# Dropping semaphore waits that other waits appear to imply, in the unrolled edge-pair pipeline (column fetch, window and pre-activation matmuls, ring accumulation)

A Trainium2 kernel in raw Bass, reviewed for correctness before it was run.

## The reference

~~~python
import numpy as np
import jax
import jax.numpy as jnp
def _softmax(x, axis=-1):
    return jax.nn.softmax(x, axis=axis)
def _gelu(x):
    return jax.nn.gelu(x, approximate=True)
def _silu(x):
    return jax.nn.silu(x)
def _sigmoid(x):
    return jax.nn.sigmoid(x)
def _layernorm(x, axis=-1, eps=1e-05):
    m = jnp.mean(x, axis=axis, keepdims=True)
    v = jnp.var(x, axis=axis, keepdims=True)
    return (x - m) / jnp.sqrt(v + eps)
def _scatter_add(tgt, idx, src, axis=0):
    return tgt.at[idx].add(src)
def _segment_sum(src, seg, n):
    return jax.ops.segment_sum(src, seg, n)
kernel_name = 'mk_gnn_resnorm_d1_gnn_r8_6c7342'
def setup_inputs(seed: int=0):
    np.random.seed(seed)
    _w = jnp.asarray
    def _rec_inputs():
        import jax
        import jax.numpy as jnp
        _gk = jax.random.key(seed)
        x = -0.0005121 + 1.001 * jax.random.normal(jax.random.fold_in(_gk, 1), (12500, 64), jnp.float32)
        _s = jax.random.randint(jax.random.fold_in(_gk, 2), (100000,), 0, 12500, jnp.int32)
        _d = jax.random.randint(jax.random.fold_in(_gk, 3), (100000,), 0, 12500, jnp.int32)
        _loop = jnp.arange(12500, dtype=jnp.int32)
        src = jnp.concatenate([_s, _d, _loop])
        dst = jnp.concatenate([_d, _s, _loop])
        _o = jnp.argsort(dst, stable=True)
        src = src[_o]
        dst = dst[_o]
        edge_attr_32 = 0.000216709 + 1.00012 * jax.random.normal(jax.random.fold_in(_gk, 12), (212500, 32), jnp.float32)
        return (x, src, dst, edge_attr_32)
    x, src, dst, edge_attr_32 = _rec_inputs()
    def _L0_gnn_setup():
        import jax, jax.numpy as jnp
        import numpy as np
        N_NODES = 6250
        N_EDGES = 100000
        D_NODE = 64
        D_EDGE = 32
        D_HID = 128
        def _mlp(x, W1, b1, W2, b2):
            return jax.nn.relu(x @ W1 + b1) @ W2 + b2
        key = jax.random.key(seed)
        ks = jax.random.split(key, 12)
        inp = {'nodes': jax.random.normal(ks[0], (N_NODES, D_NODE), dtype=jnp.float32), 'row': jax.random.randint(ks[1], (N_EDGES,), 0, N_NODES, dtype=jnp.int32), 'col': jax.random.randint(ks[2], (N_EDGES,), 0, N_NODES, dtype=jnp.int32), 'edge_features': jax.random.normal(ks[3], (N_EDGES, D_EDGE), dtype=jnp.float32)}
        d_in_msg = 2 * D_NODE + D_EDGE
        inp['mW1'] = jax.random.normal(ks[4], (d_in_msg, D_HID), dtype=jnp.float32) / np.sqrt(d_in_msg)
        inp['mb1'] = jnp.zeros((D_HID,), dtype=jnp.float32)
        inp['mW2'] = jax.random.normal(ks[5], (D_HID, D_NODE), dtype=jnp.float32) / np.sqrt(D_HID)
        inp['mb2'] = jnp.zeros((D_NODE,), dtype=jnp.float32)
        d_in_upd = 2 * D_NODE
        inp['uW1'] = jax.random.normal(ks[6], (d_in_upd, D_HID), dtype=jnp.float32) / np.sqrt(d_in_upd)
        inp['ub1'] = jnp.zeros((D_HID,), dtype=jnp.float32)
        inp['uW2'] = jax.random.normal(ks[7], (D_HID, D_NODE), dtype=jnp.float32) / np.sqrt(D_HID)
        inp['ub2'] = jnp.zeros((D_NODE,), dtype=jnp.float32)
        return inp
    _L0_gnn_all = _L0_gnn_setup()
    _L0_gnn_in = {k: v for k, v in _L0_gnn_all.items() if k in ('mW1', 'mb1', 'mW2', 'mb2', 'uW1', 'ub1', 'uW2', 'ub2')}
    del _L0_gnn_all
    return {'x': x, 'src': src, 'dst': dst, 'edge_attr_32': edge_attr_32, 'L0_gnn_mW1': _L0_gnn_in['mW1'], 'L0_gnn_mb1': _L0_gnn_in['mb1'], 'L0_gnn_mW2': _L0_gnn_in['mW2'], 'L0_gnn_mb2': _L0_gnn_in['mb2'], 'L0_gnn_uW1': _L0_gnn_in['uW1'], 'L0_gnn_ub1': _L0_gnn_in['ub1'], 'L0_gnn_uW2': _L0_gnn_in['uW2'], 'L0_gnn_ub2': _L0_gnn_in['ub2']}
def reference(x, src, dst, edge_attr_32, L0_gnn_mW1, L0_gnn_mb1, L0_gnn_mW2, L0_gnn_mb2, L0_gnn_uW1, L0_gnn_ub1, L0_gnn_uW2, L0_gnn_ub2):
    import jax
    import jax.numpy as jnp
    def _L0_gnn_ref(nodes, row, col, edge_features, mW1, mb1, mW2, mb2, uW1, ub1, uW2, ub2):
        import jax, jax.numpy as jnp
        import numpy as np
        N_NODES = 6250
        N_EDGES = 100000
        D_NODE = 64
        D_EDGE = 32
        D_HID = 128
        def _mlp(x, W1, b1, W2, b2):
            return jax.nn.relu(x @ W1 + b1) @ W2 + b2
        msg_in = jnp.concatenate([nodes[row], nodes[col], edge_features], axis=-1)
        messages = _mlp(msg_in, mW1, mb1, mW2, mb2)
        aggregated = jax.ops.segment_sum(messages, col, num_segments=nodes.shape[0])
        upd_in = jnp.concatenate([nodes, aggregated], axis=-1)
        return _mlp(upd_in, uW1, ub1, uW2, ub2)
    x = _layernorm(x + _L0_gnn_ref(x, src, dst, edge_attr_32, L0_gnn_mW1, L0_gnn_mb1, L0_gnn_mW2, L0_gnn_mb2, L0_gnn_uW1, L0_gnn_ub1, L0_gnn_uW2, L0_gnn_ub2), axis=-1)
    return x
_drawn_inputs = setup_inputs
def setup_inputs(seed=0):
    import zlib
    import numpy as np
    out = dict(_drawn_inputs(seed))
    spreads = {'L0_gnn_mb1': (0.0, 0.1),
     'L0_gnn_mb2': (0.0, 0.1),
     'L0_gnn_ub1': (0.0, 0.437),
     'L0_gnn_ub2': (0.0, 0.358)}
    factors = {}
    for name, (base, spread) in spreads.items():
        noise = np.random.default_rng([zlib.crc32(name.encode()), seed]).standard_normal(out[name].shape)
        drawn = base * np.exp(spread * noise) if base else spread * noise
        out[name] = jnp.asarray(drawn.astype(out[name].dtype))
    for name, factor in factors.items():
        out[name] = (out[name] * factor).astype(out[name].dtype)
    return out
~~~

## The kernel before

This version passed the check below.

Parts that the change does not touch are left out, as marked.

~~~python
from contextlib import ExitStack
from itertools import count as count_up
import concourse.bass as bass
from concourse import mybir
F32 = mybir.dt.float32
I32 = mybir.dt.int32
U8 = mybir.dt.uint8
ALU = mybir.AluOpType
ACT = mybir.ActivationFunctionType
AX_X = mybir.AxisListType.X
P = 128
N, E = 12500, 212500
D, DE, H = 64, 32, 128
EPS = 1e-5
TILES = 4
GE = TILES * P
PT = 2 * TILES
PW = PT * P
NG = -(-E // GE)
PAIRS = -(-E // PW)
SLOTS = 4
ITERS = PAIRS // SLOTS
LAST_PAIR = PAIRS - 1
LAST_COUNT = E - LAST_PAIR * PW
TAIL = LAST_COUNT - GE
ET = -(-E // P)
WIN = P - DE
WMAX = N - WIN
NC = 256
NP = NC // 2
CHUNKS = N // NC
LAST = (N - CHUNKS * NC) // 2
LAG = 6
ENDS = CHUNKS + 1 - (ITERS - LAG)
TURN = 8
RING = TURN * NC
DEG = 96
BLOCKS = CHUNKS + 1
PLACE_MAX = N - 1 + CHUNKS * NC
XZ = (BLOCKS - 1) * 2 * NC + 2 * NC + N - CHUNKS * NC
HIGH = (1 << 14) - NC
NEAR_END = PAIRS - 3
XC = PT * P
XN = N // XC
XLAST = (N - XN * XC) // 4
XL = 2
TABLE = [(q, P if q < XN else XLAST) for q in range(XN + 1)]
RAW = 6
FIRST = RAW + 1
PREP = 3
TWOS = 10
DFIRST = 6 * SLOTS
SI, SR = LAST_PAIR // 3, 3
ZEROS_ACT = (1, 3)
ZEROS_DVE = (0, 2, 4, 5, 6)
Q_FITS = 7
Q_WEIGHTS = 8
Q_DST = 4
Q_PAIRS = 8
X_AFTER = {0: 3, 1: 4, 3: 5, 5: 6}
ONES = 100
UPD, Y, SQUARES, SCALE, STORE, PUT = 0, 1, 2, 3, 4, 5
STAGES = ((UPD,), (Y,), (SQUARES,), (SCALE, PUT))
EARLY = 16
COL_FROM = 11
COL_EVERY = 2
COL_TILE = PT - 1
COL_ACT = 60
COL_LOADS = (12, 16, 12, 12, 8)
COL_DVE = 32
COL_GROUP = 6
DVE_FROM = COL_ACT
assert sum(COL_LOADS) == COL_ACT and all(n % 4 == 0 for n in COL_LOADS)
WORD = 4
COL_MADE = 6
BASE = 16512 + NC * WORD
TAB = (PAIRS + 2) // 2
LAST_ROWS = TILES - 1
LAST_TILES = ((LAST_ROWS, P), (TILES, TAIL))
GR = H + 1
SUM_ROWS = -(-(N + P) // P) * P
# ... lines 82 to 87 left out
def gnn_kernel(nc, x, xT, srcT, dst, dstT, edgeT, mW1, mb1, mW2T, mb2, uW1, ub1, uW2, ub2, out):
    table_src = nc.dram_tensor("table_src", (N, H), F32, kind="Internal").ap()
    table_dst = nc.dram_tensor("table_dst", (N, H), F32, kind="Internal").ap()
    sums_d = nc.dram_tensor("sums_d", (SUM_ROWS, GR), F32, kind="Internal").ap()
    with ExitStack() as ctx:
        def sb(name, shape, dt=F32):
            return ctx.enter_context(nc.sbuf_tensor(name, shape, dt))
        def pb(name, shape):
            return ctx.enter_context(nc.psum_tensor(name, shape, F32))
        def sem(name):
            return ctx.enter_context(nc.semaphore(name))
# ... lines 99 to 268 left out
        block = ctx.enter_context(nc.Block())
        def after(eng, s, value):
            if not isinstance(value, int) or value > 0:
                eng.wait_ge(s, value)
        def let(eng):
            eng.sem_inc(passed, 1)
        def cols(start, count):
# ... lines 276 to 282 left out
        def pair(it, k, back=0):
            it, k = it + (k - back) // SLOTS, (k - back) % SLOTS
            p = it * SLOTS + k
            return None if isinstance(p, int) and not 0 <= p < PAIRS else (p, it, k)
        def is_last(p):
            return isinstance(p, int) and p == LAST_PAIR
        def hot(k, j, m):
            return onehot[0:m, k, j * WIN:(j + 1) * WIN]
        def win(p, k):
            at = 2 * P + (p // 2 * P if isinstance(p, int) and p < PREP else 0)
            return ps_sum[(k + 1) % 2][0:WIN, at:at + P]
        def parts(p):
# ... lines 295 to 299 left out
        def count_of(p):
            return LAST_COUNT if is_last(p) else PW
        def steps_for_pre(p):
            return 0 if isinstance(p, int) and p < 0 else p + 2 if is_raw(p) else p
        def steps_for_sum(p):
            return 0 if isinstance(p, int) and p < 0 else p + 3
        def steps_for_window(p):
            return p - 2
# ... lines 308 to 340 left out
        def is_raw(p):
            return isinstance(p, int) and p < RAW
        def raw(r, j):
            return hid[:, r, j * D:(j + 1) * D] if r < SLOTS else raw_x[:, r - SLOTS, j, :]
# ... lines 345 to 352 left out
        def col_batches(p):
            return sum(has_cols(q) for q in range(COL_FROM, p + 1))
        def col_before(p):
            return next((q for q in range(p - SLOTS, COL_FROM - 1, -SLOTS) if has_cols(q)), None)
        def first_cols(p):
            return has_cols(p) and col_before(p) is None
        def zeroed_before(p):
            return sum(first_cols(q) for q in range(p + 1))
# ... lines 361 to 373 left out
        def column(eng, reg):
            at = eng.snap(reg, donate=True, min_val=BASE, max_val=BASE + PLACE_MAX * WORD, out_of_modulus=WORD)
            return xz[0:D, NC:XZ].bitcast(U8)[:, bass.ds(at - BASE, WORD)].bitcast(F32)
        def copy_batch(eng, copy, k, start, regs):
            for n in range(0, len(regs), COL_GROUP):
                of = [column(eng, reg) for reg in regs[n:n + COL_GROUP]]
                for col in of:
                    eng.lower_ap(col)
                for j, col in enumerate(of):
                    ins = copy(col_x[:, k, start + n + j:start + n + j + 1], col)
            return ins
        def two_columns(eng, first, second):
            def wide(reg, start):
                low = BASE - (NC - start) * WORD
                at = eng.snap(reg, donate=True, min_val=low, max_val=low + PLACE_MAX * WORD, out_of_modulus=WORD)
                return xz[0:D, start:XZ].bitcast(U8)[:, bass.ds(at - low, (NC + 1) * WORD)].bitcast(I32)[:, ::NC]
            return wide(first, NC), wide(second, 0)
        def join_batch(to, start, regs):
            for n in range(0, len(regs), COL_GROUP):
                of = [two_columns(nc.vector, *regs[n + j:n + j + 2]) for j in range(0, len(regs[n:n + COL_GROUP]), 2)]
                for two in of:
                    for col in two:
                        nc.vector.lower_ap(col)
                for j, (first, second) in enumerate(of):
                    at = start + n + 2 * j
                    ins = nc.vector.tensor_tensor(to[:, at:at + 2].bitcast(I32), first, second, ALU.bitwise_or)
            return ins
        def wait_cols(eng, p):
            if p == COL_FROM:
                eng.wait_ge(cols_tabled, 6)
            if col_before(p) is not None:
                eng.wait_ge(pe_steps, steps_for_pre(col_before(p)))
            let(eng)
        def src_by_tile(p, j, m):
            return bass.IndirectOffsetOnAxis(ap=idx_all[0:m, p * PT + j:p * PT + j + 1], axis=0)
        HALVES = (slice(0, DFIRST * PT), slice(DFIRST * PT, NG * TILES))
        def free(c, slot):
            return c - slot if isinstance(c, int) else c
        def all_nodes(eng, node, looped=True):
            for c in range(1 if looped else CHUNKS):
                for k in range(UPD, STORE + 1):
                    node(c, k, NP)
            if looped:
                with eng.Fori(1, CHUNKS) as c:
                    for k in range(UPD, STORE + 1):
                        node(c, k, NP)
            for k in range(UPD, STORE + 1):
                node(CHUNKS, k, LAST)
        def tiles(eng, tile):
            tile(0, P)
            with eng.Fori(1, ET - 1) as t:
                tile(t, P)
            tile(ET - 1, E - (ET - 1) * P)
        def blocks(eng, part):
            part(0, P)
            with eng.Fori(1, N // P) as b:
                part(b, P)
            part(N // P, N % P)
        def stored(eng, phase):
            for k in range(SLOTS):
                eng.wait_ge(rows_stored[phase][k], 16 * sum(q % SLOTS == k for q, _ in TABLE))
        def blocks_of(i):
            return slice(i * XL * XC // NC, min((i + 1) * XL * XC // NC, BLOCKS))
# ... lines 437 to 454 left out
        def _(sp):
# ... lines 456 to 458 left out
            def load_pair(p, it, k):
                count = count_of(p)
                after(sp, pe_steps, steps_for_pre(p - SLOTS))
                sp.dma_start(lhs[WIN:P, k, 0:count], edgeT[:, cols(p * PW, count)]).then_inc(edge_in[k], 16)
                here = dst[cols(p * PW, count)].rearrange("(a n) -> a n", a=1)
                sp.dma_start(dst_t[0:WIN, k, 0:count], here.broadcast_to([WIN, count])).then_inc(dst_b_in[k], 16)
            def load_two(p, it, k):
                count = count_of(p) + count_of(p + 1)
                sp.wait_ge(pe_steps, steps_for_pre(p + 1 - SLOTS))
                to = lhs[WIN:P, k:k + 2, :].rearrange("p s n -> p (s n)")[:, 0:count]
                sp.dma_start(to, edgeT[:, cols(p * PW, count)]).then_inc(edge_two_in[k // 2], 16)
# ... lines 470 to 473 left out
            def load_window(p, it, k):
                if isinstance(p, int) and SLOTS <= p < SLOTS + PREP:
                    sp.wait_ge(first_wins, 1)
                elif not (isinstance(p, int) and p < SLOTS):
                    sp.wait_ge(pe_steps, steps_for_window(p - SLOTS))
                if p < SLOTS:
                    start = sp.value_load(start_i[0:1, cols(p, 1)], min_val=0, max_val=WMAX)
# ... lines 481 to 495 left out
            for q, m in TABLE:
# ... lines 497 to 501 left out
                if q == Q_PAIRS:
                    sp.wait_ge(starts_ready, 1)
                    for p in range(PREP):
                        load_window(p, 0, p)
                    for p in range(PREP):
                        load_pair(p, 0, p)
                    load_window(PREP, 0, PREP)
                    sp.dma_start(idx_all[:, FIRST * PT:EARLY * PT], srcT[:, FIRST * PT:EARLY * PT]).then_inc(idx_rest_in, 16)
            sp.wait_ge(consts, 1)
# ... lines 511 to 517 left out
            def step(it, k):
                if isinstance(it, int) and (it, k) == (0, 1):
                    load_dst(1)
                if (it, k) == (0, 2):
                    sp.dma_start(idx_all[:, EARLY * PT:], srcT[:, EARLY * PT:PAIRS * PT]).then_inc(idx_last_in, 16)
                if pair(it, k, -SLOTS):
                    load_window(*pair(it, k, -SLOTS))
                later = pair(it, k, -PREP)
                if later and later[0] < TWOS:
                    load_pair(*later)
                elif later and later[0] % 2 == 0:
                    load_two(*later)
            with sp.If(fit == 1):
                stored(sp, 0)
                pairs(sp, step, lambda *chunk: None, lambda i: None)
                for i in range(ENDS):
                    sp.wait_ge(out_stored[i], 16 if i else 16 * (ITERS - LAG + 1))
            with sp.Else():
                for p in range(PREP):
                    sp.wait_ge(edge_in[p], 16)
                    sp.wait_ge(dst_b_in[p], 16)
                    sp.wait_ge(win_in[p], 16)
                sp.wait_ge(win_in[PREP], 16)
                sp.wait_ge(idx_rest_in, 16)
                sp.wait_ge(onehot_made, 2)
# ... lines 543 to 547 left out
                def load(t, m):
                    if isinstance(t, int) and t == 0:
                        sp.wait_ge(idx_first_in, 16)
                        for r in range(RAW):
                            sp.wait_ge(raw_got[r], 16 * PT)
                    after(sp, g_put, t * 16)
                    let(sp)
                    sp.dma_start(g_isrc[0:m, :], srcT[0:m, cols(t, 1)], allow_slow_non_contiguous=True).then_inc(g_isrc_in, 16)
                    sp.dma_start(g_idst[0:m, :], dstT[0:m, cols(t, 1)], allow_slow_non_contiguous=True).then_inc(g_idst_in, 16)
# ... lines 557 to 559 left out
                def back(b, m):
                    after(sp, g_turn, b)
                    sp.dma_start(g_old[0:m, :], sums_d[cols(b * P, m), :]).then_inc(g_back, 16)
                blocks(sp, back)
                sp.wait_ge(out_stored[0], 16 * (CHUNKS + 1))
        @block.gpsimd
        def _(pool):
# ... lines 567 to 586 left out
            for r in range(RAW):
                if r > 0:
                    pool.wait_ge(raw_got[r - 1], 16 * PT)
                for j in range(PT):
                    pool.indirect_dma_start(raw(r, j), None, x, src_by_tile(r, j, P)).then_inc(raw_got[r], 16)
            pool.wait_ge(fits_ready, 1)
            fit = pool.value_load(fits[0:1, 0:1], min_val=0, max_val=1)
            stored(pool, 0)
            def step(it, k):
# ... lines 596 to 601 left out
                for n, (j, m) in enumerate(tiles):
                    if n == 1 and p + 1 == EARLY:
                        pool.wait_ge(idx_last_in, 16)
                    if n == len(tiles) - 1 and RAW + SLOTS <= p + 1 < PAIRS:
                        pool.wait_ge(hsum_made, p + 1 - SLOTS + 1)
                    pool.indirect_dma_start(gath[0:m, k, j * H:(j + 1) * H], None, table_src, src_by_tile(p, j, m)).then_inc(gathered[k], 16)
            with pool.If(fit == 1):
                pool.wait_ge(idx_rest_in, 16)
                pairs(pool, step, lambda *chunk: None, lambda i: None)
            with pool.Else():
                stored(pool, 1)
                pool.wait_ge(lhs_made, 2)
                for p in range(PREP):
                    pool.wait_ge(edge_in[p], 16)
                    pool.wait_ge(dst_b_in[p], 16)
                nc.gpsimd.memset(g_less, 1.0).then_inc(memsets, 1)
                pool.wait_ge(memsets, 1)
                nc.gpsimd.affine_select(out=g_less, in_=g_less, compare_op=ALU.is_gt, fill=0.0, base=0,
                                        pattern=[[-1, P]], channel_multiplier=1).then_inc(g_consts, 1)
                nc.gpsimd.iota(g_spare, [[0, 1]], base=N, channel_multiplier=1,
                               allow_small_or_imprecise_dtypes=True).then_inc(g_consts, 1)
                pool.wait_ge(g_cleared, 16)
                def tile(t, m):
                    pool.wait_ge(g_isrc_in, t * 16 + 16)
                    pool.wait_ge(g_idst_in, t * 16 + 16)
                    after(pool, g_put, t * 16)
                    let(pool)
                    for got, table, ix, done in ((g_src, table_src, g_isrc, g_src_got), (g_dst, table_dst, g_idst, g_dst_got),
                                                 (g_old, sums_d, g_idst, g_old_got)):
                        pool.indirect_dma_start(got[0:m, :], None, table,
                                                bass.IndirectOffsetOnAxis(ap=ix[0:m, :], axis=0)).then_inc(done, 16)
                    pool.wait_ge(g_done, t + 1)
                    let(pool)
                    pool.indirect_dma_start(sums_d, bass.IndirectOffsetOnAxis(ap=g_iout[0:m, :], axis=0),
                                            g_new[0:m, :], None).then_inc(g_put, 16)
                tiles(pool, tile)
        @block.tensor
        def _(pe):
            pe.wait_ge(weights_in, 16)
            def window(p, it, k):
                pe.wait_ge(win_in[k], it * 16 + 16)
                pe.wait_ge(edge_w_in, 16)
                if not (isinstance(p, int) and p < PREP):
                    pe.wait_ge(rhs_made, p - 1)
                return nc.tensor.matmul(win(p, k), xwin[:, k, :], w_dst[:, :], start=True, stop=True)
            def turn_raw(p):
                pe.wait_ge(raw_got[p], 16 * PT)
                after(pe, hid_made, p - 1)
                for j in range(PT):
                    mm = nc.tensor.transpose(ps_pre[p % 2][0:D, j * P:(j + 1) * P], raw(p, j), ident[:, :])
                mm.then_inc(raw_turned, 1)
            zeroed = {i: (xdeg_zero_act, n + 1) for n, i in enumerate(ZEROS_ACT)}
            zeroed |= {i: (xdeg_zero_dve, n + 2) for n, i in enumerate(ZEROS_DVE)}
            def make_rows(phase, q, m):
                kk, w = ((P, w_src), (D, w_dst))[phase]
                pe.wait_ge(x_in[q // XL], 16)
                pe.wait_ge(*zeroed[q // XL])
                after(pe, rows_out[phase], q - 1)
                for j in range(PT if m == P else 4):
                    at = spot(q * XC + j // 2 * NC) + j % 2 if m == P else spot(q * XC) + j
                    of = slice(at, at - j % 2 + NC, 2) if m == P else slice(at, at - j + 4 * m, 4)
                    mm = nc.tensor.matmul(ps_pre[q % 2][0:m, j * H:(j + 1) * H], xz[0:kk, of], w[0:kk, :], start=True, stop=True)
                mm.then_inc(rows_made, 1)
            for q, m in TABLE:
                make_rows(0, q, m)
                if q == Q_FITS:
                    pe.wait_ge(bad_made, 2)
                    pe.wait_ge(starts_made, 1)
                    nc.tensor.matmul(ps_sum[0][0:1, PAIRS:PAIRS + 1], bad[:, :], ones[0:SI, 0:1], start=True, stop=False)
                    nc.tensor.matmul(ps_sum[0][0:1, PAIRS:PAIRS + 1], bad_x[:, :], ones[0:1, 0:1], start=False, stop=True)
                    nc.tensor.matmul(ps_sum[0][:, 0:SI * SR], ones[0:SI, :], spread[:, :, :].rearrange("p i k -> p (i k)"),
                                     start=True, stop=True)
                    nc.tensor.matmul(ps_sum[0][:, SI * SR:PAIRS], ones[0:1, :], low_x[:, :],
                                     start=True, stop=True).then_inc(bad_summed, 1)
                if q == Q_WEIGHTS:
                    pe.wait_ge(node_w_in, 16 * 7)
                    nc.tensor.matmul(ps_node[:, 0:H], mw2t[:, :], uw1b[:, :], start=True, stop=True)
                    nc.tensor.matmul(ps_node[0:DEG + 1, H:2 * H], mb2c[:, :], uw1b[:, :], start=True, stop=True).then_inc(node_w, 1)
            pe.wait_ge(fits_ready, 1)
            fit = pe.value_load(fits[0:1, 0:1], min_val=0, max_val=1)
            def pre(p, it, k):
                to = ps_pre[k % 2]
                pe.wait_ge(lhs_made, p + 1)
                edges_here(pe, p, it, k)
                pe.wait_ge(rhs_made, p + 1)
                if is_raw(p):
                    pe.wait_ge(raw_copied, p + 1)
                    pe.wait_ge(raw_zero, 1)
                    for j in range(PT):
                        nc.tensor.matmul(to[:, j * H:(j + 1) * H], lhs[:, k, j * P:(j + 1) * P], rhs[:, k, :], start=True, stop=False)
                        mm = nc.tensor.matmul(to[:, j * H:(j + 1) * H], raw_t[:, j * P:(j + 1) * P], w_src[:, :], start=False, stop=True)
                    mm.then_inc(raw_pre, 1)
                    return
                pe.wait_ge(hsum_made, p - 1)
                for j, m in tiles_of(p):
                    by_cols = has_cols(p) and (j == col_tile(p) or j == TILES and is_last(p))
                    mm = nc.tensor.matmul(to[0:m, j * H:(j + 1) * H], lhs[:, k, j * P:j * P + m], rhs[:, k, :], start=True,
                                          stop=not by_cols)
                    if by_cols:
                        if j == col_tile(p):
                            pe.wait_ge(cols_act, col_batches(p) + is_last(p))
                            pe.wait_ge(cols_dve, 2 * col_batches(p))
                        of = col_x[:, k if j == col_tile(p) else PAIRS % SLOTS, 0:m]
                        mm = nc.tensor.matmul(to[0:m, j * H:(j + 1) * H], of, w_src[0:D, :], start=False, stop=True)
                return mm
            def summing(p, it, k):
                bank = ps_sum[k % 2]
                pe.wait_ge(hid_made, p + 1)
                if is_last(p):
                    pe.wait_ge(last_made, len(LAST_TILES))
                pe.wait_ge(onehot_made, p + 1)
                after(pe, added, 2 * (p - 1))
                pe.wait_ge(rhs_made, min(p + SLOTS, PAIRS) if isinstance(p, int) else p + SLOTS)
                for j, m in tiles_of(p):
                    nc.tensor.matmul(bank[:, 0:WIN], hid[0:m, k, j * H:(j + 1) * H], hot(k, j, m),
                                     start=(j == 0), stop=(m == TAIL or j == PT - 1))
                return nc.tensor.matmul(bank[:, P:P + WIN], deg[0:WIN, k:k + 1].broadcast_to([WIN, P]), ident[0:WIN, 0:WIN],
                                        start=True, stop=True)
            def step(it, k):
# ... lines 721 to 730 left out
                if before and is_raw(before[0]):
                    pre(*before)
                if pair(it, k, -1) and not is_raw(pair(it, k, -1)[0]):
                    done = pre(*pair(it, k, -1))
                if pair(it, k, -PREP):
                    done = window(*pair(it, k, -PREP))
                done.then_inc(pe_steps, 1)
            def tail(i):
                if i in (0, 2):
                    summing(*pair(ITERS, 0, 2 - i // 2)).then_inc(pe_steps, 1)
            def node(c, k, m, i=0, general=False):
                bank = ps_ends[i]
                if k == UPD:
                    if general:
                        pe.wait_ge(g_copied, 2 * (N // P + 1))
                    else:
                        done = {CHUNKS - 1: NEAR_END, CHUNKS: PAIRS}[c] if isinstance(c, int) and c >= CHUNKS - 1 else (c + (LAG - 1)) * SLOTS
                        pe.wait_ge(added, 2 * done)
                        if i:
                            pe.wait_ge(hsum_made, PAIRS - 1)
                    after(pe, yout_made, free(c, i))
                    if isinstance(c, int) or not general:
                        pe.wait_ge(node_w_out, 2)
                    at = chunk(c, 2 * m)
                    ring = None if general else cols(c * NC % RING, 2 * m)
                    sums, degs = (xz[:, sums_of(c, 2 * m)], xz[DEG:DEG + 1, at]) if general else (agg[:, ring], deg_sum[:, ring])
                    nc.tensor.matmul(bank[:, 0:2 * m], w_agg[:, :], sums, start=True, stop=False)
                    if not general and c > 0 and c % TURN == 0:
                        over = slice(RING, RING + WIN)
                        nc.tensor.matmul(bank[:, 0:WIN], w_agg[:, :], agg[:, over], start=False, stop=False)
# ... lines 761 to 774 left out
            with pe.If(fit == 1):
                pe.wait_ge(rows_out[0], len(TABLE))
                turn_raw(0)
                pe.wait_ge(w_dst_in, 32)
                for p in range(PREP):
                    mm = window(p, 0, p)
                mm.then_inc(first_wins, 1)
                pairs(pe, step, node, tail)
            with pe.Else():
# ... lines 784 to 795 left out
                def part(b, m):
                    pe.wait_ge(g_back, b * 16 + 16)
                    after(pe, g_copied, 2 * b)
                    nc.tensor.transpose(ps_turn[0][:, 0:m], g_old[0:m, 0:H], ident[0:m, 0:m])
                    nc.tensor.transpose(ps_turn[1][0:DEG + 1, 0:m], g_old[0:m, GR - DEG - 1:GR], ident[0:m, 0:m]).then_inc(g_turn, 1)
# ... lines 801 to 803 left out
        def _(act):
# ... lines 805 to 824 left out
            def copy_window(p, it, k):
                act.wait_ge(first_wins, 1) if isinstance(p, int) and p < PREP else act.wait_ge(pe_steps, steps_for_window(p))
                after(act, added, 2 * (p - SLOTS))
                nc.scalar.copy(rhs[0:WIN, k, :], win(p, k)).then_inc(rhs_made, 1)
# ... lines 829 to 857 left out
            def relu_last(p, it, k):
                act.wait_ge(pe_steps, steps_for_pre(p))
                for j, m in LAST_TILES:
                    at = slice(j * H, (j + 1) * H)
                    nc.scalar.activation(hid[0:m, k, at], ps_pre[k % 2][0:m, at], ACT.Relu).then_inc(last_made, 1)
            def step(it, k):
# ... lines 864 to 884 left out
                if p + 2 == LAST_PAIR:
                    act.wait_ge(pe_steps, steps_for_pre(PAIRS - SLOTS))
                    let(act)
                    held = load_regs(act, PAIRS, 0, TAIL)
# ... lines 889 to 931 left out
        def _(dve):
# ... lines 933 to 953 left out
            for lo, hi, ba in sets:
                link(nc.vector.tensor_scalar(lo, lo, float(WMAX), None, ALU.min))
                link(nc.vector.tensor_tensor(hi, hi, lo, ALU.subtract))
                link(nc.vector.tensor_scalar(hi, hi, float(WIN - 1), 0.0, ALU.subtract, ALU.max))
# ... lines 958 to 966 left out
            link(nc.vector.tensor_reduce(latest[:, :], late[:, :], AX_X, ALU.max))
            link(nc.vector.tensor_scalar(latest[:, :], latest[:, :], 0.0, None, ALU.max))
            link(nc.vector.tensor_tensor(latest[:, :], latest[:, :], ps_sum[0][0:1, PAIRS:PAIRS + 1], ALU.add))
            nc.vector.tensor_scalar(fits[:, :], latest[:, :], 0.0, None, ALU.is_equal).then_inc(fits_ready, 1)
            nc.vector.tensor_copy(start_i[:, :], ps_sum[0][0:1, 0:PAIRS])
            link(nc.vector.tensor_copy(start_b[:, :], ps_sum[0][:, 0:PAIRS]))
# ... lines 973 to 984 left out
            relative(0)
            link(nc.vector.tensor_scalar(place[:, :], start_b[:, :], lane[:, 0:1], None, ALU.add))
            link(nc.vector.tensor_copy(ps_iota[:, 0:WIN], iota[:, :]))
            dve.sem_inc(starts_ready, 1)
            def onehots(p, it, k):
                after(dve, pe_steps, steps_for_sum(p - SLOTS))
                for first, t, m in parts(p):
                    to = onehot[0:m, k, first * WIN:(first + t) * WIN].rearrange("p (t w) -> p t w", t=t)
# ... lines 993 to 996 left out
            def turned(p, it, k):
                count = count_of(p)
                dst_here(dve, p, it, k)
                after(dve, pe_steps, steps_for_sum(p - SLOTS))
                whole = lhs[0:WIN, k, 0:count]
                nc.vector.tensor_scalar(whole, whole.bitcast(I32), place[0:WIN, cols(p, 1)], 0.0, ALU.is_equal,
# ... lines 1003 to 1009 left out
            for i in range(1, -(-N // RING)):
                ins = (nc.vector.tensor_scalar(turns, start_b[DE:DE + 1, :], float(RING), None, ALU.is_ge) if i == 1 else
                       nc.vector.scalar_tensor_tensor(out=turns, in0=start_b[DE:DE + 1, :], scalar=float(i * RING), in1=turns, op0=ALU.is_ge, op1=ALU.add))
                link(ins)
            nc.vector.scalar_tensor_tensor(out=ring_i[:, :], in0=turns, scalar=float(-RING), in1=start_b[DE:DE + 1, :], op0=ALU.mult,
                                           op1=ALU.add).then_inc(rings_made, 1)
            dve.wait_ge(fits_ready, 1)
            fit = dve.value_load(fits[0:1, 0:1], min_val=0, max_val=1)
            def add_gathered(p, it, k):
                if isinstance(p, int) and p == RAW:
                    dve.wait_ge(hsum_made, RAW)
                dve.wait_ge(pe_steps, steps_for_pre(p))
                dve.wait_ge(gathered[k], got(p))
                if first_cols(p):
                    dve.wait_ge(gath_zero, zeroed_before(p))
                if is_last(p):
                    dve.wait_ge(last_made, len(LAST_TILES))
                at = slice(0, rows_of(p) * H)
                nc.vector.tensor_tensor(hid[:, k, at], ps_pre[k % 2][:, at], gath[:, k, at], ALU.add).then_inc(hsum_made, 1)
                if first_cols(p + SLOTS):
                    dve.wait_ge(hsum_made, p + 1)
                    nc.vector.memset(gath[:, k, COL_TILE * H:PW], 0.0).then_inc(gath_zero, 1)
            starts = {}
            def load_starts(p):
                regs = [dve.alloc_register(f"start{p + i}") for i in range(SLOTS)]
                dve.load(regs, ring_i[0:1, p:p + SLOTS])
                starts.update((p + i, reg) for i, reg in enumerate(regs))
            def place_sums(p):
                at = bass.ds(dve.snap(starts.pop(p), donate=True, min_val=0, max_val=RING - 1), WIN)
                dve.lower_ap(agg[:, at])
                dve.lower_ap(deg_sum[:, at])
                return at
            def add_sums(p, it, k, at=None):
                if at is None:
                    at = place_sums(p)
                dve.wait_ge(pe_steps, steps_for_sum(p))
                after(dve, added, 2 * p)
                after(dve, ring_zero, zeroed[0])
                nc.vector.tensor_tensor(agg[:, at], agg[:, at], ps_sum[k % 2][:, 0:WIN], ALU.add).then_inc(added, 1)
                nc.vector.tensor_tensor(deg_sum[:, at], deg_sum[:, at], ps_sum[k % 2][DEG:DEG + 1, P:P + WIN], ALU.add).then_inc(added, 1)
            zeroed = [0]
            def clear(at):
                for sums in (agg, deg_sum):
                    nc.vector.memset(sums[:, at], 0.0).then_inc(ring_zero, 1)
                    zeroed[0] += 1
            def step(it, k):
                if isinstance(it, int) and (it, k) == (1, 0):
                    relative(1)
                before = pair(it, k, 1)
                if before and not is_raw(before[0]):
                    add_gathered(*before)
                if not (isinstance(it, int) and pair(it, k)[0] < 2):
                    onehots(*pair(it, k))
                p = it * SLOTS + k
                if p % SLOTS == SLOTS - 1:
                    load_starts(p - SLOTS + 1)
                at = place_sums(p - 3) if p >= 3 else None
                if p == COL_MADE:
                    dve.wait_ge(idx_last_in, 16)
                    for at_f, at_i in ((slice(0, LAST_PAIR), slice(COL_TILE, LAST_PAIR * PT, PT)),
                                       (slice(LAST_PAIR, 2 * TAB), slice(LAST_PAIR * PT + LAST_ROWS, LAST_PAIR * PT + LAST_ROWS + 2 * TAB - LAST_PAIR))):
                        nc.vector.tensor_copy(col_f[:, at_f], idx_all[:, at_i]).then_inc(cols_listed, 1)
                if p == COL_MADE + 2:
                    dve.wait_ge(cols_turned, 1)
                    table = col_tab[0:TAB, :, :]
                    parts_of = tuple((col_tab[0:TAB, :, at], float(low)) for at, low in (
                        (slice(0, DVE_FROM), BASE), (slice(DVE_FROM, P, 2), BASE), (slice(DVE_FROM + 1, P, 2), BASE - NC * WORD)))
                    nc.vector.tensor_copy(table, ps_node[0:TAB, 0:2 * P].rearrange("p (h n) -> p h n", n=P)).then_inc(cols_tabled, 1)
                    dve.wait_ge(cols_tabled, 1)
                    nc.vector.tensor_scalar(high_i[0:TAB, :, :], table, HIGH, 2, ALU.bitwise_and, ALU.logical_shift_left).then_inc(cols_tabled, 1)
                    dve.wait_ge(cols_tabled, 2)
                    nc.vector.scalar_tensor_tensor(out=table, in0=table, scalar=float(WORD), in1=high_i[0:TAB, :, :], op0=ALU.mult,
                                                   op1=ALU.add).then_inc(cols_tabled, 1)
                    dve.wait_ge(cols_tabled, 3)
                    for to, low in parts_of:
                        nc.vector.tensor_scalar(to, to, low, None, ALU.add).then_inc(cols_tabled, 1)
                if has_cols(p + 1):
                    to, start = (k + 1) % SLOTS, DVE_FROM + COL_DVE
# ... lines 1088 to 1109 left out
            def node(c, k, m, i=0, general=False):
                whole = [m, 2, D]
                if k == SCALE:
                    dve.wait_ge(dev_made, c + 1)
                    after(dve, out_stored[i], 0 if i else c * 16)
                    nc.vector.reciprocal(stat[0:m, i, 0, :], stat[0:m, i, 3, :]).then_inc(inv_made, 1)
                    dve.wait_ge(inv_made, c + 1)
                    inv = stat[0:m, i, 0, :].rearrange("p (j a) -> p j a", a=1)
                    yc = ps_ends[i][0:m, 2 * P:2 * P + 2 * D].rearrange("p (j f) -> p j f", j=2)
                    nc.vector.tensor_tensor(yout[0:m, i, :, :], yc, inv.broadcast_to(whole), ALU.mult).then_inc(yout_made, 1)
                    if not general and c + TURN <= CHUNKS:
                        clear(cols(c * NC % RING, NC))
                        if c > 0 and c % TURN == 0:
# ... lines 1123 to 1135 left out
            with dve.Else():
# ... lines 1137 to 1139 left out
                for q, m in TABLE:
                    dve.wait_ge(rows_made, len(TABLE) + q + 1)
                    after(dve, rows_stored[1][q % SLOTS], q // SLOTS * 16)
                    n = PT if m == P else 4
                    nc.vector.tensor_tensor(rows[1][0:m, q % SLOTS, 0:n * H].rearrange("p (j h) -> p j h", j=n),
# ... lines 1145 to 1152 left out
                def tile(t, m):
# ... lines 1154 to 1159 left out
                    dve.wait_ge(g_mm, t + 1)
                    then(nc.vector.tensor_scalar(g_same[0:m, 0:m], ps_turn[0][0:m, 0:m], g_dcol[0:m, :], None, ALU.is_equal), 2)
                    then(nc.vector.tensor_tensor(g_tmp[0:m, 0:m], g_same[0:m, 0:m], g_less[0:m, 0:m], ALU.mult), 3)
                    then(nc.vector.tensor_reduce(g_again[0:m, :], g_tmp[0:m, 0:m], AX_X, ALU.max), 4)
# ... lines 1164 to 1176 left out
def kernel(**inputs):
# ... lines 1178 to 1193 left out
    for name, a in zip(names, laid):
        a = _np.ascontiguousarray(a)
        arrays[f"in_{name}_dram"] = a
        args.append(nc.dram_tensor(f"in_{name}_dram", a.shape, _mybir.dt.from_np(a.dtype), kind="ExternalInput").ap())
    args.append(nc.dram_tensor("out_0_dram", (N, D), F32, kind="ExternalOutput").ap())
# ... lines 1199 to 1202 left out
~~~

## The change

The fast path is a fully unrolled pipeline over 208 edge pairs, and each engine spends sequencer time on waits that an earlier wait of the same engine already implies. The change removes the slot-reuse wait before column fetches and the `rhs_made` waits of later windows and non-raw pre-activations. It also removes the `pe_steps` wait of `add_sums` inside the loop, and the repeated waits on `edge_w_in` and `ring_zero`. Waits stay at the start and at the end of the pipeline, where the implying instruction is not there yet or no longer there.

~~~diff
--- before.py
+++ after.py
@@ -400,11 +400,8 @@
             return ins
         def wait_cols(eng, p):
             if p == COL_FROM:
                 eng.wait_ge(cols_tabled, 6)
-            if col_before(p) is not None:
-                eng.wait_ge(pe_steps, steps_for_pre(col_before(p)))
-            let(eng)
         def src_by_tile(p, j, m):
             return bass.IndirectOffsetOnAxis(ap=idx_all[0:m, p * PT + j:p * PT + j + 1], axis=0)
         HALVES = (slice(0, DFIRST * PT), slice(DFIRST * PT, NG * TILES))
         def free(c, slot):
@@ -639,10 +636,11 @@
         def _(pe):
             pe.wait_ge(weights_in, 16)
             def window(p, it, k):
                 pe.wait_ge(win_in[k], it * 16 + 16)
-                pe.wait_ge(edge_w_in, 16)
-                if not (isinstance(p, int) and p < PREP):
+                if isinstance(p, int) and p < PREP:
+                    pe.wait_ge(edge_w_in, 16)
+                elif p < PREP + 2:
                     pe.wait_ge(rhs_made, p - 1)
                 return nc.tensor.matmul(win(p, k), xwin[:, k, :], w_dst[:, :], start=True, stop=True)
             def turn_raw(p):
                 pe.wait_ge(raw_got[p], 16 * PT)
@@ -682,10 +680,10 @@
             def pre(p, it, k):
                 to = ps_pre[k % 2]
                 pe.wait_ge(lhs_made, p + 1)
                 edges_here(pe, p, it, k)
-                pe.wait_ge(rhs_made, p + 1)
                 if is_raw(p):
+                    pe.wait_ge(rhs_made, p + 1)
                     pe.wait_ge(raw_copied, p + 1)
                     pe.wait_ge(raw_zero, 1)
                     for j in range(PT):
                         nc.tensor.matmul(to[:, j * H:(j + 1) * H], lhs[:, k, j * P:(j + 1) * P], rhs[:, k, :], start=True, stop=False)
@@ -1041,14 +1039,18 @@
                 return at
             def add_sums(p, it, k, at=None):
                 if at is None:
                     at = place_sums(p)
-                dve.wait_ge(pe_steps, steps_for_sum(p))
+                if p >= PAIRS - 3:
+                    dve.wait_ge(pe_steps, steps_for_sum(p))
                 after(dve, added, 2 * p)
-                after(dve, ring_zero, zeroed[0])
+                if zeroed[0] > awaited[0]:
+                    dve.wait_ge(ring_zero, zeroed[0])
+                    awaited[0] = zeroed[0]
                 nc.vector.tensor_tensor(agg[:, at], agg[:, at], ps_sum[k % 2][:, 0:WIN], ALU.add).then_inc(added, 1)
                 nc.vector.tensor_tensor(deg_sum[:, at], deg_sum[:, at], ps_sum[k % 2][DEG:DEG + 1, P:P + WIN], ALU.add).then_inc(added, 1)
             zeroed = [0]
+            awaited = [0]
             def clear(at):
                 for sums in (agg, deg_sum):
                     nc.vector.memset(sums[:, at], 0.0).then_inc(ring_zero, 1)
                     zeroed[0] += 1
~~~

## The check

The check is the build for the chip, then a run in the instruction-level simulator with its race detector on. The run must end, and the outputs must be finite and agree with the reference within bounds. The ways it can end:

A. it passes
B. a data race: two accesses to the same memory (SBUF, PSUM or DRAM) that nothing orders, a PSUM bank conflict among them
C. a semaphore race: a wait that different increments can meet, or an increment or clear that is not ordered with a wait and can change what the wait sees
D. deadlock or hang: instructions wait on each other for ever, whether the build finds the cycle, the simulator stops, or the run times out
E. NaN or inf turns up in an output or on the way
F. wrong values: finite, but they differ from the reference by more than the check allows
G. a read of memory that was never written or still holds another tile's data, or an access out of bounds
H. the build refuses the kernel: no space, an operand or instruction that the hardware rules do not allow, or a check of the builder such as low-precision accumulation
I. the chip stops the program with an error

## The review, before the run

**Numbers.** E = 212500 and PW = 1024 give PAIRS = 208, LAST_PAIR = 207 and ITERS = 52. PE step s holds summing(s-2), pre(s+1) for non-raw pairs and window(s+3), then raises `pe_steps` to s+1. This matches `steps_for_sum(p) = p + 3`, `steps_for_pre(p) = p` and `steps_for_window(p) = p - 2`. Pair indices in this path must be Python ints: `starts.pop(p)` and `range(COL_FROM, p + 1)` need them. So `elif p < PREP + 2` and the `awaited` counter are decided at build time, in program order.

**window(p), p >= 5.** It reuses the PSUM columns of window(p-2), so it needs `rhs_made >= p-1`. summing(p-5), apparently earlier in the same PE step, waits for `min(p + SLOTS, PAIRS)`, which is p-1 here. Windows 3 and 4 keep the explicit wait. Safe.

**edge_w_in.** It is a one-time load, waited for at windows 0 to 2 on the same engine. Safe.

**pre(p), non-raw.** It needs `rhs_made >= p+1`. summing(p-3) comes earlier in step p-1 and waits for p-3+4 = p+1. Raw pairs keep their wait. Safe.

**wait_cols.** Overwriting a `col_x` slot needs pre(p-4) finished.
- DVE fetches columns of pair s+1 or s+2 in step s, after add_gathered(s-1) waited for `pe_steps >= s-1`. It needs s-2 at most.
- ACT is covered through `copy_window` and `hsum_made`, by the visible code.
- `cols_tabled` still reaches 1+1+1+3 = 6 before the first fetch.
- Dropping `let` removes only an increment of `passed`, which no visible code waits on.

**ring_zero.** The increments and the wait are all on DVE, and each new `clear` raises `zeroed` above `awaited`, so the next add waits. Safe.

**PSUM banks in steady state.** copy_window(p+5) shares the bank of add_sums(p), and still waits for `added >= 2(p+1)`. summing(p+2) waits for the same count. Both are unchanged.

**add_sums(p), the doubtful place.** DVE step s runs add_sums(s-3), as `place_sums(p - 3)` shows. It reads `ps_sum[k % 2]`, which summing(s-3) writes in PE step s-1, so it needs `pe_steps >= s`.

The other DVE waits on `pe_steps` in step s are add_gathered(s-1) at s-1 and onehots(s) at s-1. The wait that can supply s is in `turned`: turned(q) waits for `steps_for_sum(q - SLOTS)` = q-1. In the loop, turned(s+1), or turned(s+2) if it looks two ahead, covers the read, provided it precedes add_sums.

At the end the cover stops. The last turned is pair 207, and it waits only for 206. The new guard `if p >= PAIRS - 3` keeps the wait for 205, 206 and 207. For p = 204, in step 207, the read needs 207:
- add_gathered(206) gives 206.
- onehots(207) gives 203+3 = 206.
- turned(208) does not exist, because `pair` returns None there.
- add_sums(203) needs 206 and is covered.

summing(204) is in PE step 206, after the increment that makes 206. Nothing visible orders its PSUM write before DVE's two reads of the same bank. `added`, `ring_zero` and `gathered` do not carry that fact. `dev_made` for the chunk at that slot comes from PE's Y stage in an earlier slot, so it should not carry it either.

Only add_gathered(207), which waits for 207, could close the hole, and only if the hidden code runs it before add_sums(204). The visible step runs pair s-1, so pair 207 falls naturally in the tail, after step 207. By the `turned` argument the guard should start at PAIRS - SLOTS = 204.

Timing may well give the right values, but a detector that follows happens-before would report PE's write against DVE's read. No wait was added, so a hang is unlikely. Shapes, layouts and numerics are untouched.

**Least trust:** `if p >= PAIRS - 3` in `add_sums`, for pair 204.

A 0.36, B 0.56, C 0.03, D 0.01, E 0.005, F 0.02, G 0.005, H 0.005, I 0.005

Forecast: B

## The result

The version failed with a data race.

~~~text
PsumBankConflict: PSUM bank conflict (core 0): DVE READ(ps_sum0) and the earlier PE WRITE(ps_sum0) both use PSUM bank 4, partitions 0-31, and nothing orders them: the earlier instruction is PE instruction #4343 and engine DVE is only synchronized with PE instructions through #4330. Two engines may not access one 2048-byte PSUM bank within the same 32-partition quadrant at the same time, reads included and whether or not their bytes overlap (here partitions 0-127 on PE and 0-127 on DVE): the bank is one single-ported RAM per partition and the hardware does not arbitrate. On trn2 the NEFF runs to completion and NRT reports TRAINIUM_NC_ERROR_TYPE_PSUM_COLLISION (NRT_EXEC_COMPLETED_WITH_ERR, code 1004), a colliding read can return corrupted data and a colliding Activation or DVE write is mostly dropped; measured for every pairing of a PE write, an Activation read or write and a DVE read or write in one block, clean across quadrants and across banks. Order the two with a semaphore wait, or put them on different banks. (neuron-cc's scheduler fences such pairs, in a pass concourse does not run; Tile serializes the accesses to each PSUM bank.)
Prior Instruction I-13096 :  PE Matmult out=[dt.float32@ps_sum0_set+128:[[512, 128], [1, 96]]] in=[dt.float32@ident_set:[[128, 96], [1, 96]], dt.float32@deg_set:[[4, 96], [0, 128]]] start_tensor_calc=True stop_tensor_calc=True tile_size=(128, 128) tile_position=(0, 0) 
Current Instruction I-30662 : DVE TensorTensor wait:S[added]>=408 out=[dt.float32@agg_set:R[DVE_tmp_30653][[2144, 128], [1, 96]]] in=[dt.float32@agg_set:R[DVE_tmp_30653][[2144, 128], [1, 96]], dt.float32@ps_sum0_set:[[512, 128], [1, 96]]] op=AluOpType.add  update:S[added]++1
~~~

## The repair

A later version passed the same check. Against the failing version:

~~~diff
--- before.py
+++ after.py
@@ -1034,19 +1034,19 @@
                 starts.update((p + i, reg) for i, reg in enumerate(regs))
             def place_sums(p):
                 at = bass.ds(dve.snap(starts.pop(p), donate=True, min_val=0, max_val=RING - 1), WIN)
                 dve.lower_ap(agg[:, at])
                 dve.lower_ap(deg_sum[:, at])
                 return at
             def add_sums(p, it, k, at=None):
                 if at is None:
                     at = place_sums(p)
-                if p >= PAIRS - 3:
+                if p >= PAIRS - SLOTS:
                     dve.wait_ge(pe_steps, steps_for_sum(p))
                 after(dve, added, 2 * p)
                 if zeroed[0] > awaited[0]:
                     dve.wait_ge(ring_zero, zeroed[0])
                     awaited[0] = zeroed[0]
                 nc.vector.tensor_tensor(agg[:, at], agg[:, at], ps_sum[k % 2][:, 0:WIN], ALU.add).then_inc(added, 1)
                 nc.vector.tensor_tensor(deg_sum[:, at], deg_sum[:, at], ps_sum[k % 2][DEG:DEG + 1, P:P + WIN], ALU.add).then_inc(added, 1)
             zeroed = [0]
             awaited = [0]
~~~

## Why

**Cause.** Inside `add_sums`, the wait `dve.wait_ge(pe_steps, steps_for_sum(p))` is now emitted only under `if p >= PAIRS - 3:`, that is for pairs 205, 206 and 207. Pair 204 also needs it.

**Which pair failed.** The failing DVE instruction carries `wait:S[added]>=408`. The code emits `after(dve, added, 2 * p)`, so p = 204 and k = 0, and it reads `ps_sum[0]`. The PE instruction has `deg_set` as an input and writes `ps_sum0_set+128` over 96 columns. That is the closing matmul of `summing`, `bank[:, P:P + WIN]`. Its `deg` input has no column offset, so k = 0 there too, which fits summing(204).

**Arithmetic.**
- PE step s contains summing(s-2). The tail shows the lag, since `pair(ITERS, 0, 2 - i // 2)` yields 206 and then 207.
- The step ends with `done.then_inc(pe_steps, 1)`, so summing(204), in step 206, is complete once `pe_steps` reaches 207. This is `steps_for_sum(204)`.
- DVE runs add_sums(204) in its step 207, as `place_sums(p - 3)` shows.
- Up to there the visible `pe_steps` waits give DVE at most 206: add_gathered(206) waits for 206, and onehots(207) waits for 203 + 3 = 206.
- `turned(q)` waits for q - 1. For earlier pairs that look-ahead wait is the visible one that can stand in for the deleted one. Its last call is pair 207, which gives 206. It covers add_sums(203), which needs 206, and falls one short for 204.

DVE therefore knows only of work through PE step 205, while the matmuls of summing(204) lie in the next step. This agrees with the message that DVE is synchronised only through #4330 while the write is #4343. `added` and `ring_zero` are raised by DVE itself and say nothing about PE.

The two instructions in the message use different columns of the bank (128 to 223 against 0 to 95), and the tool still reports a bank conflict. The same missing wait also leaves the matmuls of summing(204) into `bank[:, 0:WIN]` unordered with this read, and there the columns are the same.

**The repair.** The only changed line is `if p >= PAIRS - SLOTS:`. It lowers the first guarded pair from 205 to 204, so DVE waits for `pe_steps >= 207`. In step 206 that increment sits on the last matmul of pre(207), later in PE order than summing(204). This is a real ordering that removes the cause and does not merely quiet the check. The new bound is also the natural one: `turned` reaches back by SLOTS pairs, so the last SLOTS pairs have no `turned` to vouch for them.

**Not involved.** The removals in `wait_cols`, `window` and `pre`, the wait on `edge_w_in` and the `awaited` counter all remain in the version that passed.

**Not settled.** The body of DVE's `step` around `turned` and `add_sums` is partly left out, so the exact look-ahead of `turned` is not shown. With a look-ahead of one, two or three pairs the bound stays 206. The thirteen-instruction gap between #4330 and #4343 cannot be counted out from the printed lines.

## On a chip

Harm is possible on a chip. The Trainium skill's PSUM page says that a PE write and a VectorE read on one bank and quadrant at once end in status 1004 and can return wrong data; by the code, a read that came early without overlapping would add stale or unfinished sums. Whether the two really come close enough in time for this one pair is not shown.

## The review in hindsight

The review forecast B and named the pair, the bank and the two sides of the conflict.

The deciding step was to ask which other DVE wait replaces the deleted one, then follow that substitute to its last call: "The last turned is pair 207, and it waits only for 206", against "For p = 204, in step 207, the read needs 207". It then set this against the guard and derived PAIRS - SLOTS as the right start, which is the repair.

One weak point remains. It argued that `dev_made` "should not carry it either" without counting the node slots, since those lines are left out. The run bears out that nothing carried the order.

## What to carry to other kernels

When a wait is dropped because another wait implies it, write down which instruction supplies the implication and on which trip that instruction runs for the last time. If the supplier looks back by SLOTS pairs and stops with the last pair, the final SLOTS pairs need their own wait unless another wait is shown to cover them, and a guard one pair short leaves the reads of one pair unordered, as here. Check the order per PSUM bank rather than per column, because a PE write and a DVE read of disjoint columns in one bank and the same 32-partition quadrant still conflict when nothing orders them.
